# A change to a kernel

A Trainium2 kernel in raw Bass. Each change is traced through the code before it is run; then its result is given, and at the end why.

## The inputs

From the reference program:

~~~python
kernel_name = 'mk_gps_d2_gnn_r16_c5dbf4'
~~~

The reference program's inputs, by name, type and shape:

~~~text
x: float32 [625, 512]
src: int32 [20625]
dst: int32 [20625]
edge_attr_20: float32 [20625, 20]
edge_attr_4: float32 [20625, 4]
edge_weight: float32 [20625]
L0_gnn_W_l: float32 [512, 512]
L0_gnn_W_r: float32 [512, 512]
L0_gnn_b: float32 [512]
L0_mix_W_qkv: float32 [1536, 512]
L0_mix_W_proj: float32 [512, 512]
L0_mix_b_proj: float32 [512]
L0_ffn_r_w1: float32 [512, 128]
L0_ffn_r_b1: float32 [128]
L0_ffn_r_w2: float32 [128, 3]
L0_ffn_r_b2: float32 [3]
L0_ffn_wq0: float32 [512, 512]
L0_ffn_wk0: float32 [512, 512]
L0_ffn_wv0: float32 [512, 512]
L0_ffn_wo0: float32 [512, 512]
L0_ffn_wq1: float32 [512, 512]
L0_ffn_wk1: float32 [512, 256]
L0_ffn_wv1: float32 [512, 256]
L0_ffn_wo1: float32 [512, 512]
L0_ffn_wq2: float32 [512, 512]
L0_ffn_wk2: float32 [512, 64]
L0_ffn_wv2: float32 [512, 64]
L0_ffn_wo2: float32 [512, 512]
L1_gnn_w_in2f_s: float32 [128, 32]
L1_gnn_w_in2f_v: float32 [128, 32]
L1_gnn_W1: float32 [20, 32]
L1_gnn_b1: float32 [32]
L1_gnn_W2: float32 [32, 192]
L1_gnn_b2: float32 [192]
L1_gnn_w_f2o1_s: float32 [64, 128]
L1_gnn_w_f2o1_v: float32 [64, 128]
L1_gnn_w_f2o2_s: float32 [128, 128]
L1_gnn_w_f2o2_v: float32 [128, 128]
L1_mix_Wq: float32 [512, 512]
L1_mix_bq: float32 [512]
L1_mix_Wk: float32 [512, 512]
L1_mix_bk: float32 [512]
L1_mix_Wv: float32 [512, 512]
L1_mix_bv: float32 [512]
L1_mix_Wp: float32 [512, 512]
L1_mix_bp: float32 [512]
L1_ffn_positions: float32 [128, 512]
L1_ffn_scales: float32 [128]
L1_ffn_value_weight: float32 [128, 512, 512]
L1_ffn_out_W: float32 [512, 512]
L1_ffn_out_b: float32 [512]
~~~

## The kernel

This version passes the check below. Parts that the changes do not touch are left out, as marked.

~~~python
import concourse.bass as bass
import concourse.mybir as mybir
from contextlib import ExitStack
F32 = mybir.dt.float32
F32R = mybir.dt.float32r
BF16 = mybir.dt.bfloat16
F16 = mybir.dt.float16
I32 = mybir.dt.int32
ALU = mybir.AluOpType
ACT = mybir.ActivationFunctionType
AX = mybir.AxisListType
N = 625
D = 512
P = 125
T = N // P
K = D // 128
NT = 628
HN = NT // 2
E = 20625
ET = E // P
CH = 15
NCH = ET // CH
COUNT_CHUNKS = 2
COUNTS = -(-NCH // COUNT_CHUNKS)
COUNT_BANKS = 6
F_FIRST = 1
HALF = 313
FIELD = 4096.0
ROUND = 1.5 * 2.0 ** 35
CENTRE = FIELD / 2 - 1
GROUPS = 3
GT = 56
# ... lines 33 to 39 stand in the diff
EDGE_STEPS = 7
HOT_S = 3
R = 20
F = 32
# ... lines 44 to 61 left out
TILES = [(0, 1), (2, 3), (4,)]
CONTEXT = [("num", 0)]
for i in range(1, T):
    CONTEXT += [("num", i), ("ct", i - 1)]
# ... lines 66 to 72 stand in the diff
UNITS += [("mean", 0), ("hidden", 0), ("logits", 0)] + [(s, i) for s, n in (("xt1", T), ("q1", K), ("k1", K), ("v1", 3)) for i in range(n)]
ITEMS = HEADS * T
# ... lines 75 to 86 left out
UNITS += [(s, i) for s, n in (("xt2", T), ("hn", 2), ("q2", 3), ("k2", 3), ("qT2", T), ("v2", 3), ("kv2", 1)) for i in range(n)]
UNITS += [(s + "2", i) for s, i in CONTEXT] + [("proj2", i) for i in range(3)]
UNITS += [("os1", 0), ("ov1", 0), ("ov1", 1), ("ov1", 2), ("o2", 0), ("o2", 1), ("o2", 2)]
UNITS += [(s, i) for s, n in (("length", 1), ("xt3", T), ("dist", 1), ("outT", T), ("final", 3)) for i in range(n)]
# ... lines 91 to 103 stand in the diff
def splits(unit):
    return sum(u[0] in SPLIT for u in UNITS[:NUMBER[unit] + 1])
# ... lines 106 to 113 left out
def build(nc, A, out):
    with ExitStack() as ctx:
        def sb(name, shape, dt, scope=ctx):
            return scope.enter_context(nc.sbuf_tensor(name, shape, dt))
        def sem(name):
            return ctx.enter_context(nc.semaphore(name))
        X = sb("X", [P, T, D], F32)
        XN = sb("XN", [P, T, D], F32)
        XTh = sb("XTh", [128, K, NT], F32R)
        XTl = sb("XTl", [128, K, NT], F32R)
        with ExitStack() as s:
# ... lines 125 to 127 left out
            factor = sb("factor", [P, GROUPS * GT, 4], F32, s)
            b1c = sb("b1c", [GROUPS * F, 1], F32, s)
            W1d = sb("W1d", [GROUPS * R, GROUPS * F], F32, s)
            W2d = sb("W2d", [GROUPS * F + 1, GROUPS * 128], F32, s)
            W2h = sb("W2h", [GROUPS * F + 1, GROUPS * 128], F32R, s)
            W2l = sb("W2l", [GROUPS * F + 1, GROUPS * 128], F32R, s)
            soft = sb("soft", [GROUPS * F, 2, FT * P], F32, s)
            fields_b = sb("fields_b", [P, T - 2, 2, HALF], F32, s)
        with ExitStack() as s:
            RAW = sb("RAW", [128, 2, 2, K, D], F32, s)
            TS = sb("TS", [128, 4, 2, D], F32, s)
        with ExitStack() as s:
            sb("below_gat", [128, 3, K, D], F32, s)
            gatW = sb("gatW", [P, 3, CH, 128], F32, s)
        Wraw, Wh, Wl = ([None, None] for _ in range(3))
        for i in (1, 0):
            Wraw[i], Wh[i], Wl[i] = sb(f"Wraw{i}", [128, K, D], F32), sb(f"Wh{i}", [128, K, D], F32R), sb(f"Wl{i}", [128, K, D], F32R)
        rows = sb("rows", [P, 4, D], F32)
# ... lines 146 to 151 left out
        rdeg = sb("rdeg", [P, T], F32)
# ... lines 153 to 173 left out
        dstI = sb("dstI", [P, ET], I32)
        iota16 = sb("iota16", [P, NT], F16)
        PS = ctx.enter_context(nc.psum_tensor("PS", [128, 8, 512], F32))
        with ExitStack() as area:
# ... lines 178 to 196 stand in the diff
            with ExitStack() as s:
                VAh = sb("VAh", [P, T, PAIRS, VW], F32R, s)
                VAl = sb("VAl", [P, T, PAIRS, VW], F32R, s)
            with ExitStack() as s:
                XWh = sb("XWh", [P, T, D], F32R, s)
                XWl = sb("XWl", [P, T, D], F32R, s)
# ... lines 203 to 205 left out
                sig = sb("sig", [P, T, D], F32, s)
# ... lines 207 to 212 left out
        with ExitStack() as s:
            OTh = sb("OTh", [128, K, NT], F32R, s)
            OTl = sb("OTl", [128, K, NT], F32R, s)
# ... lines 216 to 287 left out
        rows_loaded = sem("rows_loaded")
        w_loaded = [sem(f"w_loaded{i}") for i in range(2)]
        w_split = sem("w_split")
        w_rounded = sem("w_rounded")
# ... lines 292 to 295 left out
        drained_v = sem("drained_v")
# ... lines 297 to 305 left out
        copied = sem("copied")
        added = sem("added")
        at_upper = sem("at_upper")
        at_ready = sem("at_ready")
        at_final = sem("at_final")
        raised = sem("raised")
        lowered = sem("lowered")
        sig_ready = sem("sig_ready")
# ... lines 314 to 327 left out
        f_inputs = sem("f_inputs")
        radial_loaded = [sem(f"radial_loaded{i}") for i in range(2)]
        f_first = sem("f_first")
        f_abs = sem("f_abs")
        f_exp = sem("f_exp")
        f_ln = sem("f_ln")
        f_relu = sem("f_relu")
        f_padded = sem("f_padded")
        f_hidden = sem("f_hidden")
        f_upper = sem("f_upper")
        f_lower = sem("f_lower")
        f_second = sem("f_second")
        f_scaled = sem("f_scaled")
        f_stored = [sem(f"f_stored{i}") for i in range(2)]
# ... lines 342 to 386 left out
        v_product = sem("v_product")
# ... lines 388 to 395 stand in the diff
            body(0, 0, 0)
# ... lines 397 to 432 left out
        def wait_drained(eng, unit):
            eng.wait_ge(drained_s if unit[0] in BY_SCALAR else drained_v, drains(unit))
        def move_rows(eng, dst, src, done):
            for r in ROW_PARTS:
                eng.dma_start(dst[r], src[r]).then_inc(done, 16)
# ... lines 438 to 441 left out
        def _(sp):
# ... lines 443 to 456 left out
            for i, n in ((2, "L1_mix_bq"), (3, "L1_mix_bk")):
                move_rows(sp, rows[:, i, :], A[n].rearrange("(a d) -> a d", a=1).to_broadcast([P, D]), rows_loaded)
            def load_weight(w):
                name = name_of(w)
                if name[:2] == "F_":
# ... lines 462 to 468 stand in the diff
                sp.dma_start(W1d[g * R:(g + 1) * R, g * F:(g + 1) * F], A["W1"]).then_inc(f_consts, 16)
                sp.dma_start(b1c[g * F:(g + 1) * F, :], A["b1"].rearrange("(p a) -> p a", a=1)).then_inc(f_consts, 16)
                sp.dma_start(W2d[g * F:(g + 1) * F, g * 128:(g + 1) * 128], A["W2"]).then_inc(f_consts, 16)
                sp.dma_start(W2d[GROUPS * F:GROUPS * F + 1, g * 128:(g + 1) * 128], A["b2"].rearrange("(a d) -> a d", a=1)).then_inc(f_consts, 16)
            move_rows(sp, cut[:], A["cut"], f_consts)
# ... lines 474 to 485 stand in the diff
                    for i, n in ((0, "L1_mix_bv"), (1, "L1_mix_bp")):
                        move_rows(sp, rows[:, i, :], A[n].rearrange("(a d) -> a d", a=1).to_broadcast([P, D]), rows2_loaded)
# ... lines 488 to 494 stand in the diff
                load_weight(w)
            sp.wait_ge(filled, NUMBER[("kv2", 0)] + 1)
            for i in range(2):
                sp.wait_ge(f_stored[i], LANDED * FPAIRS)
# ... lines 499 to 502 left out
            def v_load(m, parity):
                src = A["values"][bass.ds(2 * m, 2)].rearrange("a (p k) e -> p a k e", k=K)
                sp.dma_start(RAW[:, parity], src).then_inc(v_loaded[parity], 16)
            sp.wait_ge(w_split, WEIGHT["out_W"])
            sp.wait_ge(filled, NUMBER[("proj2", 2)] + 1)
# ... lines 508 to 517 left out
            sp.dma_start(scales[:], A["scales"].rearrange("(a b n) -> a b n", a=1, b=1).to_broadcast([P, 1, ANCHORS])).then_inc(anchors_loaded, 16)
# ... lines 519 to 529 left out
            sp.wait_ge(stored, LANDED * len(TILES))
        @block.gpsimd
        def _(pool):
# ... lines 533 to 540 left out
            g.iota(iotaI[:], pattern=[[1, NT]], base=0, channel_multiplier=0).then_inc(consts_zeroed, 1)
            pool.wait_ge(consts_zeroed, 2)
            g.affine_select(out=ident[:], in_=ident[:], compare_op=ALU.not_equal, fill=1.0, base=0,
                            pattern=[[-1, 128]], channel_multiplier=1).then_inc(consts_ready, 1)
# ... lines 545 to 554 stand in the diff
            g.tensor_copy(W2h[:], W2d[:]).then_inc(f_inputs, 1)
            g.tensor_tensor(factor[:, :, 0:4:3], cut[:].unsqueeze(2).to_broadcast([P, GROUPS * GT, 2]),
                            scalarY[:].unsqueeze(2).to_broadcast([P, GROUPS * GT, 2]), ALU.mult)
            g.tensor_scalar(factor[:, :, 1], cut[:], IS3, 1.0, ALU.mult, ALU.mult)
            g.tensor_copy(factor[:, :, 2], cut[:]).then_inc(f_inputs, 1)
            pool.wait_ge(f_inputs, 2)
            g.tensor_tensor(W2l[:], W2d[:], W2h[:].bitcast(F32), ALU.subtract).then_inc(f_inputs, 1)
            pool.wait_ge(hot_ready, NCH)
            split_weight(0)
            pool.wait_ge(f_padded, 1)
            for n in range(FSTEPS):
                pool.wait_ge(f_upper, n + 1)
# ... lines 567 to 577 stand in the diff
                    for m, tiles in enumerate(TILES):
                        j = slice(tiles[0], tiles[-1] + 1)
                        pool.wait_ge(sig_ready, m + 1)
                        g.tensor_tensor(XN[:, j], XN[:, j], sig[:, j], ALU.mult).then_inc(silu_step, 1)
                        pool.wait_ge(silu_step, m + 1)
                        g.tensor_tensor(X[:, j], X[:, j], XN[:, j], ALU.add).then_inc(x_silu, 1)
# ... lines 584 to 586 left out
            for i in range(ITEMS):
                pool.wait_ge(rinv_ready, i + 1)
                g.tensor_scalar(prob[:, i % 4, 0:N], prob[:, i % 4, 0:N], rinv[:, i:i + 1], 1.0,
                                ALU.mult, ALU.mult).then_inc(prob_ready, 1)
# ... lines 591 to 593 left out
            g.tensor_tensor(INs[:, :, 1], INr[:], INs[:, :, 0].bitcast(F32), ALU.subtract).then_inc(in_split, 1)
            split_weight(WEIGHT["L1_k"])
            pool.wait_ge(xn_ready, 3 * T)
            pool.wait_ge(rows2_loaded, 2 * LANDED)
            g.tensor_tensor(X[:], X[:], rows[:, 1:2, :].to_broadcast([P, T, D]), ALU.add).then_inc(x_bias2, 1)
            def gather(t):
                c, u = t // CH, t % CH
                if u == 0:
                    if c == 2:
                        pool.wait_ge(filled, NUMBER[("v2", 2)] + 1)
# ... lines 604 to 630 left out
            g.tensor_scalar(anchorm[:], anchors[:], -2.0, 1.0, ALU.mult, ALU.mult).then_inc(anchors_step, 1)
# ... lines 632 to 634 left out
            g.tensor_tensor(anchorl[:], anchorm[:], anchorh[:].bitcast(F32), ALU.subtract).then_inc(anchors_step, 1)
            def operand_lowers(m, parity, _):
                for j in range(OPERANDS):
                    pool.wait_ge(op_upper, OPERANDS * m + j + 1)
                    g.tensor_tensor(OPl[:, j], operand_source(j, parity), OPh[:, j].bitcast(F32), ALU.subtract).then_inc(op_lower, 1)
                if before(m, 1):
                    pool.wait_ge(xn_ready, 4 * T)
                    pool.wait_ge(rows3_loaded, LANDED)
                    g.tensor_tensor(X[:], X[:], rows[:, 2:3, :].to_broadcast([P, T, D]), ALU.add).then_inc(x_bias3, 1)
# ... lines 644 to 646 left out
        def _(act):
# ... lines 648 to 651 left out
            def upper(unit, dst, src, scale=1.0):
                a.activation(dst, src, ACT.Copy, scale=scale).then_inc(upper_ready, 1)
# ... lines 654 to 663 stand in the diff
                    wait_filled(u)
                    upper(u, XTh[:, :, tile_columns(j)], slot(u)[:, 0, 0:K * P].rearrange("p (k n) -> p k n", k=K))
# ... lines 666 to 668 left out
            def softplus(j):
                for i in range(2):
# ... lines 671 to 677 left out
                    a.activation(soft[:, i], z, ACT.Abs, bias=b1c[:, 0:1]).then_inc(f_abs, 1)
                    a.activation(hidden_h[:, n], z, ACT.Relu, bias=b1c[:, 0:1]).then_inc(f_relu, 1)
                    if j < FPAIRS - 1:
                        radial_load(act, n + 2, i)
                for i in range(2):
                    act.wait_ge(f_abs, 2 * j + i + 1)
                    a.activation(soft[:, i], soft[:, i], ACT.Exp, scale=-1.0).then_inc(f_exp, 1)
                for i in range(2):
                    act.wait_ge(f_exp, 2 * j + i + 1)
                    act.wait_ge(f_relu, 2 * j + i + 1)
                    a.activation(soft[:, i], soft[:, i], ACT.Ln, scale=0.5, bias=halfc[0:GROUPS * F, 0:1]).then_inc(f_ln, 1)
            for c in range(NCH):
                m = c // COUNT_CHUNKS
                if c == count_end(m):
                    for s in range(T):
                        n = T * m + s
                        act.wait_ge(counted, T * c + s + 1)
                        if m >= 2:
                            act.wait_ge(added, n - T + 1)
                        f = count_fields(m, s)
                        a.activation(f[:, 0, :], PS[0:P, count_bank(n), 0:HALF], ACT.Identity, bias=roundc[:, 1:2]).then_inc(copied, 1)
                        act.wait_ge(copied, n + 1)
                        a.activation(f[:, 1, :], f[:, 0, :], ACT.Identity, bias=roundc[:, 0:1]).then_inc(raised, 1)
                if c == NCH - 2:
                    weight_upper(0)
# ... lines 703 to 732 stand in the diff
                n_full[0] += 1
                act.wait_ge(value_ready, n_full[0])
                upper(unit, dst, src)
# ... lines 736 to 744 left out
            def context_upper(stage, dst):
                for j in range(T):
# ... lines 747 to 754 stand in the diff
                              lambda b: b[0:P, 0:len(tiles) * D].rearrange("p (t d) -> p t d", d=D))
            weight_upper(5)
            for m, tiles in enumerate(TILES):
                u = ("v0", m)
                wait_filled(u)
                if m == 0:
                    wait_filled(("agg", 2))
# ... lines 762 to 779 left out
            for part, n in ATTENTION:
# ... lines 781 to 793 left out
                if part == "probT":
                    turned = n
# ... lines 796 to 893 left out
        def _(dve):
            v = nc.vector
            step = [0]
            def link(ins):
                step[0] += 1
                ins.then_inc(vector_step, 1)
                dve.wait_ge(vector_step, step[0])
# ... lines 901 to 916 left out
            def wait_filled(unit):
                dve.wait_ge(filled, NUMBER[unit] + 1)
            def rest(unit, dst, value, upper_part, units=1):
                dve.wait_ge(upper_ready, splits(unit))
                v.tensor_tensor(dst, value, upper_part.bitcast(F32), ALU.subtract).then_inc(drained_v, units)
# ... lines 922 to 951 left out
            for c in range(NCH):
# ... lines 953 to 959 left out
                if c == count_end(m):
                    for s in range(T):
# ... lines 962 to 964 left out
                        if m == 0:
                            v.tensor_scalar(f[:, 1, :], f[:, 1, :], ROUND, None, ALU.subtract).then_inc(lowered, 1)
                            dve.wait_ge(lowered, n + 1)
                            v.tensor_tensor(f[:, 0, :], f[:, 0, :], f[:, 1, :], ALU.subtract).then_inc(added, 1)
                        else:
                            v.scalar_tensor_tensor(out=f[:, 0, :], in0=f[:, 1, :], scalar=ROUND, in1=f[:, 0, :],
                                                   op0=ALU.subtract, op1=ALU.subtract).then_inc(lowered, 1)
                            dve.wait_ge(added, n - T + 1)
# ... lines 973 to 975 left out
                            v.tensor_tensor(AT[:, s, 0, :], AT[:, s, 0, :], f[:, 0, :], ALU.subtract).then_inc(added, 1)
# ... lines 977 to 981 left out
                        v.tensor_tensor(hidden_h[:, n], hidden_h[:, n], soft[:, i], ALU.add).then_inc(f_hidden, 1)
# ... lines 983 to 1030 stand in the diff
                if len(valued) >= 3:
                    wait_drained(dve, valued[-3])
                valued.append(unit)
                return full[:, (len(valued) - 1) % 3]
            def value(unit, write, finish):
                buf = buffer_for(unit)
                wait_filled(unit)
# ... lines 1038 to 1041 left out
            def flush():
                while pend:
                    pend.pop(0)()
            def relu(unit, dst, up, rows_, cols, width):
                def view(buf):
                    return buf[0:rows_, 0:cols * width].rearrange("p (c n) -> p c n", c=cols)
                value(unit, lambda buf: v.tensor_scalar(view(buf), slot(unit)[0:rows_, 0:cols, 0:width], 0.0, DH ** -0.5,
                                                        ALU.max, ALU.add).then_inc(value_ready, 1),
# ... lines 1050 to 1055 stand in the diff
            flush()
            for m, tiles in enumerate(TILES):
                u, j = ("v0", m), slice(tiles[0], tiles[-1] + 1)
# ... lines 1059 to 1062 left out
            def blocks_rest(stage, kvh, kvl, zeroed):
# ... lines 1064 to 1074 left out
                ins.then_inc(drained_v, 1)
# ... lines 1076 to 1137 left out
                u, j = ("v1", m), slice(tiles[0], tiles[-1] + 1)
# ... lines 1139 to 1141 left out
            for i in range(ITEMS + LAG + 2):
# ... lines 1143 to 1153 left out
                _, head, turned = attention_steps(i - 1)
# ... lines 1155 to 1164 left out
                u, j = ("proj1", m), slice(tiles[0], tiles[-1] + 1)
# ... lines 1166 to 1404 left out
            for m, tiles in enumerate(TILES):
                u, j = ("final", m), slice(tiles[0], tiles[-1] + 1)
                wait_filled(u)
                v.tensor_tensor(X[:, j], slot(u)[0:P, 0:len(tiles), :], X[:, j], ALU.add).then_inc(drained_v, 1)
        @block.tensor
# ... lines 1410 to 1418 stand in the diff
                mm(dst, lh, rl, start=False, stop=False, skip_group_check=resumed)
                return mm(dst, ll, rh, start=False, stop=stop, skip_group_check=resumed)
            def finish(ins):
                ins.then_inc(filled, 1)
            def transposes(stage, xn_count, src=XN, interleaved=False):
                for j in range(T):
                    u = (stage, j)
                    begin(u)
                    if xn_count is not None:
                        pe.wait_ge(xn_ready, xn_count + j + 1)
                    for k in range(K):
# ... lines 1430 to 1436 stand in the diff
                    pe.wait_ge(w_split, w + 1)
                for i, t in enumerate(tiles):
                    if turned:
                        wait_drained(pe, (turned, t))
# ... lines 1441 to 1451 stand in the diff
                    begin(u)
                    if f == 0:
                        pe.wait_ge(w_split, w + 1)
                    c = slice(f * 128, (f + 1) * 128)
# ... lines 1456 to 1462 stand in the diff
            transposes("xt0", 0)
            wait_drained(pe, ("xt0", T - 1))
            def first_layer(j):
                for i in range(2):
                    n = 2 * j + i
                    pe.wait_ge(radial_loaded[i], 16 * (j + 1))
                    if j > 0:
                        pe.wait_ge(f_abs, n - 1)
                        pe.wait_ge(f_relu, n - 1)
                    mm(PS[0:GROUPS * F, 6 + i, 0:FT * P], W1d[:], radial[:, i], start=True, stop=True).then_inc(f_first, 1)
            for c in range(NCH):
                m, parity = c // COUNT_CHUNKS, c % 2
                pe.wait_ge(hot_ready, c + 1)
                for s in range(T):
                    n = T * m + s
                    if c == m * COUNT_CHUNKS and n >= COUNT_BANKS:
                        pe.wait_ge(copied, n - COUNT_BANKS + 1)
# ... lines 1480 to 1483 left out
                if c == F_FIRST:
# ... lines 1485 to 1504 stand in the diff
            for j in range(T):
                for s in range(T):
# ... lines 1507 to 1513 stand in the diff
                begin(u)
                for i, t in enumerate(tiles):
# ... lines 1516 to 1526 stand in the diff
                wait_drained(pe, ("k" + n, 2))
                wait_drained(pe, ("v" + n, 2))
                pe.wait_ge(v_padded, 1 if n == "0" else 2)
                for r in range(PAIRS):
                    c, i = slice(r * 128, (r + 1) * 128), r % 2 * VW
                    for t in range(T):
                        ins = product(slot(u)[:, r // 2, i:i + VW], (kh[:, t, c], kl[:, t, c]), (vh[:, t, r], vl[:, t, r]), t == 0, t == T - 1)
                finish(ins)
                bh, bl = kv
# ... lines 1536 to 1542 stand in the diff
                        if t == 0:
# ... lines 1544 to 1570 left out
            wait_drained(pe, ("hidden", 0))
# ... lines 1572 to 1580 stand in the diff
                    item = n
                    u, r, o = ("score", item), item // T // 2, 64 * (item // T % 2)
                    begin(u)
                    if item == 0:
                        wait_drained(pe, ("k1", K - 1))
# ... lines 1586 to 1602 left out
                if part == "probT":
                    turned = n
                    u = ("probT", turned)
                    begin(u)
                    pe.wait_ge(prob_ready, turned + 1)
                    for t in range(T):
                        dst = slot(u)[0:P, t // 4, (t % 4) * P:(t % 4 + 1) * P]
# ... lines 1610 to 1616 stand in the diff
                begin(u)
# ... lines 1618 to 1658 left out
            for m, tiles in enumerate(TILES):
# ... lines 1660 to 1664 left out
                for i, t in enumerate(tiles):
                    for c in range(4):
                        left, w = (os1T[:], out2_s) if c == 0 else (ov1T[:, c - 1], out2_v)
# ... lines 1668 to 1686 left out
            def duo_products(m, parity, _):
# ... lines 1688 to 1693 left out
                def added(n):
# ... lines 1695 to 1746 left out
def kernel(**inputs):
# ... lines 1748 to 1794 left out
    A = {n: nc.dram_tensor("in_" + n, x.shape, mb.dt.from_np(x.dtype), kind="ExternalInput").ap() for n, x in arrays.items()}
# ... lines 1796 to 1799 left out
~~~

## The check

Each version is built for the chip and then run in the instruction-level simulator with its race detector on. The run must end, and the outputs must be finite and agree with the reference within bounds. A version can fail by a data race, a semaphore race, a deadlock, NaN or inf, wrong values, a read of memory that it has not written, or a refusal by the build. The simulator fills memory that was never written with NaN and refuses most reads of bytes that still belong to an earlier tile.

## Change 1, to the kernel above

~~~diff
--- before.py
+++ after.py
@@ -33,7 +33,7 @@
 FT = 4
 FSTEPS = GT // FT
 FPAIRS = FSTEPS // 2
-SPLIT_AFTER = FPAIRS // 2
+HALVES = 2 * FSTEPS
 ROW_PARTS = (slice(0, 112), slice(112, P))
 LANDED = 16 * len(ROW_PARTS)
 F_CONSTS = 16 * 4 * GROUPS + 2 * LANDED
@@ -66,7 +66,7 @@
 CONTEXT += [("ct", T - 1)]
 CONTEXT_AND_ROWS = CONTEXT[:-1] + [("proj", 0)] + CONTEXT[-1:] + [("proj", 1), ("proj", 2)]
 UNITS = [(s, i) for s, n in (
-    ("xt0", T), ("xwl", 3), ("deg", 1), ("agg", 3), ("xwr", 3), ("q0", K), ("k0", 3), ("v0", 3), ("kv0", 1))
+    ("xt0", T), ("xwl", 3), ("deg", 1), ("agg", 3), ("q0", K), ("xwr", 3), ("k0", 3), ("v0", 3), ("kv0", 1))
     for i in range(n)]
 UNITS += [(s + "0", i) for s, i in CONTEXT_AND_ROWS]
 LAG = 2
@@ -91,13 +91,33 @@
 BY_SCALAR = {"score", "ov1"}
 SPLIT = {"xt0", "xwl", "q0", "k0", "v0", "kv0", "ct0", "xt1", "q1", "k1", "v1", "probT", "attn",
          "xt2", "k2", "v2", "qT2", "kv2", "ct2", "xt3", "outT"}
-WEIGHTS = [("L0_gnn_W_l", ("xwl", 2)), ("L0_gnn_W_r", ("xwr", 2)), ("L0_q", ("q0", K - 1)),
+WEIGHTS = [("L0_gnn_W_l", ("xwl", 2)), ("L0_q", ("q0", K - 1)), ("L0_gnn_W_r", ("xwr", 2)),
            ("L0_k", ("k0", 2)), ("L0_v", ("v0", 2)), ("L0_proj", ("proj0", 2)),
            ("F_q", ("q1", K - 1)), ("F_k", ("k1", K - 1)), ("F_v", ("v1", 2)), ("F_o", ("proj1", 2)),
            ("L1_q", ("q2", 2)), ("L1_k", ("k2", 2)), ("L1_v", ("v2", 2)), ("L1_p", ("proj2", 2)),
            ("out_W", ("final", 2))]
 NUMBER = {u: n for n, u in enumerate(UNITS)}
 WEIGHT = {n: i for i, (n, _) in enumerate(WEIGHTS)}
+SIDE = (0, 0, 1, 0, 1, 0, 0, 1, 0, 1, 0, 1, 0, 1, 0)
+LOADS = [SIDE[:w + 1].count(SIDE[w]) for w in range(len(WEIGHTS))]
+SHARER = [max((e for e in range(w) if SIDE[e] == SIDE[w]), default=None) for w in range(len(WEIGHTS))]
+BESIDE_FILTERS = [("xwl", t) for t in range(T)] + [("deg", t) for t in range(T)] + [("agg", t) for t in range(T)]
+HALVES_AFTER = (2, 4, 6, 9, 11, 12, 13, 14, 15, 16, 19, 22, 25, 28, 28)
+SLOT = {u: n % 4 for n, u in enumerate(UNITS)}
+for n in range(NUMBER[("xwl", 0)], NUMBER[("agg", 2)] + 1):
+    SLOT[UNITS[n]] = 3 - (n - NUMBER[("xwl", 0)]) % 2
+SLOT_USER = {u: max((e for e in range(n) if SLOT[UNITS[e]] == SLOT[u]), default=None) for n, u in enumerate(UNITS)}
+def unit_ending(stage, t):
+    if stage == "deg":
+        return ("deg", 0) if t == T - 1 else None
+    for m, tiles in enumerate(TILES):
+        if t == tiles[-1]:
+            return stage, m
+    return None
+def halves_beside(n):
+    return range(HALVES_AFTER[n - 1] if n else 0, HALVES_AFTER[n])
+def steps_freed(n):
+    return [h // 2 + 2 for h in halves_beside(n) if h % 2 and h // 2 + 2 < FSTEPS]
 def drains(unit):
     mine = unit[0] in BY_SCALAR
     return sum((u[0] in BY_SCALAR) == mine for u in UNITS[:NUMBER[unit] + 1])
@@ -178,19 +198,21 @@
             with ExitStack() as s:
                 hotS = sb("hotS", [P, 2, CH, N + 1], BF16, s)
                 hotD = sb("hotD", [P, 2, CH, HALF + 1], BF16, s)
-                srcI = sb("srcI", [P, ET], I32, s)
-                dstF = sb("dstF", [P, ET], F32, s)
-                dstHigh = sb("dstHigh", [P, ET], F32, s)
                 dstMod = sb("dstMod", [P, ET], F32, s)
                 dstWeight = sb("dstWeight", [P, ET], F32, s)
                 with ExitStack() as early:
                     iotaI = sb("iotaI", [P, NT], I32, early)
+                    srcI = sb("srcI", [P, ET], I32, early)
+                    dstF = sb("dstF", [P, ET], F32, early)
+                    dstHigh = sb("dstHigh", [P, ET], F32, early)
                 fields_a = sb("fields_a", [P, 2, 2, HALF], F32, s)
+                sb("below_AT", [P, 790 - 196], F32, s)
                 AT = sb("AT", [P, T, 2, HALF], F32, s)
                 hidden_h = sb("hidden_h", [GROUPS * F, FSTEPS, FT * P], F32, s)
             ATh = sb("ATh", [P, T, NT], F32R, area)
             ATl = sb("ATl", [P, T, NT], F32R, area)
             with ExitStack() as s:
+                sb("below_hT", [P, 2 * T * D], F32, s)
                 hTh = sb("hTh", [GROUPS * F + 1, 2, FT * P], F32R, s)
                 hTl = sb("hTl", [GROUPS * F + 1, 2, FT * P], F32R, s)
                 filt = sb("filt", [P, 2, FT, GROUPS * 128], F32, s)
@@ -388,8 +410,7 @@
         v_added = sem("v_added")
         stored = sem("stored")
         def slot(unit):
-            s = 2 * (NUMBER[unit] % 4)
-            return PS[:, s:s + 2, :]
+            return PS[:, 2 * SLOT[unit]:2 * SLOT[unit] + 2, :]
         def name_of(w):
             return WEIGHTS[w][0]
         def for_chunks(eng, body):
@@ -462,7 +483,7 @@
                     src = A["ffn"][bass.ds(option, 1), "qkvo".index(name[2])].rearrange("a (k p) n -> p (a k) n", p=128)
                 else:
                     src = A[name].rearrange("(k p) n -> p k n", p=128)
-                sp.dma_start(Wraw[w % 2][:], src).then_inc(w_loaded[w % 2], 16)
+                sp.dma_start(Wraw[SIDE[w]][:], src).then_inc(w_loaded[SIDE[w]], 16)
             load_weight(0)
             sp.wait_ge(f_zeroed, 2)
             for g in range(GROUPS):
@@ -474,12 +495,14 @@
             move_rows(sp, scalarY[:], A["scalar_y"], f_consts)
             for i in range(2):
                 radial_load(sp, i, i)
+            sp.wait_ge(w_split, SHARER[1] + 1)
+            load_weight(1)
             for n in range(FSTEPS):
                 i, g = n % 2, GROUPS * FT
                 sp.wait_ge(f_scaled, 2 * n + 2)
                 move_rows(sp, filters[:, n * g:(n + 1) * g, :], filt[:, i].rearrange("p s (g f) -> p (s g) f", f=128), f_stored[i])
-            load_weight(1)
-            for w in range(2, WEIGHT["out_W"]):
+            load_weight(2)
+            for w in range(3, WEIGHT["out_W"]):
                 if name_of(w) == "L1_k":
                     wait_drained(sp, ("proj1", 2))
                     sp.dma_start(INr[:], A["w_in"].rearrange("(k p) n -> p k n", p=128)).then_inc(in_loaded, 16)
@@ -488,7 +511,7 @@
                 if name_of(w) == "L1_p":
                     wait_drained(sp, ("hn", 1))
                     move_rows(sp, nodes.rearrange("(j p) f -> p j f", p=P), hnode[:], nodes_stored)
-                sp.wait_ge(w_split, w - 1)
+                sp.wait_ge(w_split, SHARER[w] + 1)
                 if name_of(w) == "F_q":
                     sp.wait_ge(chosen, 1)
                     option = sp.value_load(choice[0:1, 0:1], min_val=0, max_val=2)
@@ -545,10 +568,10 @@
             g.tensor_copy(iota16[:], iotaI[:]).then_inc(consts_ready, 1)
             def split_weight(w):
                 if w == WEIGHT["out_W"]:
-                    pool.wait_ge(w_loaded[w % 2], 16 * (w // 2 + 1))
-                    g.tensor_copy(Wh[w % 2][:], Wraw[w % 2][:]).then_inc(w_rounded, 1)
+                    pool.wait_ge(w_loaded[SIDE[w]], 16 * LOADS[w])
+                    g.tensor_copy(Wh[SIDE[w]][:], Wraw[SIDE[w]][:]).then_inc(w_rounded, 1)
                 pool.wait_ge(w_rounded, w + 1)
-                g.tensor_tensor(Wl[w % 2][:], Wraw[w % 2][:], Wh[w % 2][:].bitcast(F32), ALU.subtract).then_inc(w_split, 1)
+                g.tensor_tensor(Wl[SIDE[w]][:], Wraw[SIDE[w]][:], Wh[SIDE[w]][:].bitcast(F32), ALU.subtract).then_inc(w_split, 1)
             g.memset(W1d[:], 0.0).then_inc(f_zeroed, 1)
             g.memset(W2d[:], 0.0).then_inc(f_zeroed, 1)
             pool.wait_ge(f_consts, F_CONSTS)
@@ -567,11 +590,10 @@
                 if n >= 2:
                     pool.wait_ge(f_second, 2 * n - 2)
                 g.tensor_tensor(hTl[0:GROUPS * F, n % 2], hidden_h[:, n], hTh[0:GROUPS * F, n % 2].bitcast(F32), ALU.subtract).then_inc(f_lower, 1)
+            split_weight(1)
             pool.wait_ge(xn_ready, T)
             pool.wait_ge(rows_loaded, 4 * LANDED)
             g.tensor_tensor(X[:], X[:], rows[:, 1:2, :].to_broadcast([P, T, D]), ALU.add).then_inc(x_bias, 1)
-            pool.wait_ge(f_scaled, 2 * FSTEPS)
-            split_weight(1)
             for w in range(2, WEIGHT["F_v"] + 1):
                 if w == 4:
                     pool.wait_ge(x_bias, 1)
@@ -654,10 +676,10 @@
             def wait_filled(unit):
                 act.wait_ge(filled, NUMBER[unit] + 1)
             def weight_upper(w):
-                act.wait_ge(w_loaded[w % 2], 16 * (w // 2 + 1))
-                if w >= 2:
-                    wait_filled(WEIGHTS[w - 2][1])
-                a.activation(Wh[w % 2][:], Wraw[w % 2][:], ACT.Copy).then_inc(w_rounded, 1)
+                act.wait_ge(w_loaded[SIDE[w]], 16 * LOADS[w])
+                if SHARER[w] is not None:
+                    wait_filled(WEIGHTS[SHARER[w]][1])
+                a.activation(Wh[SIDE[w]][:], Wraw[SIDE[w]][:], ACT.Copy).then_inc(w_rounded, 1)
             def transposed_upper(stage):
                 for j in range(T):
                     u = (stage, j)
@@ -703,30 +725,26 @@
                 if pair_behind(c) is not None:
                     softplus(pair_behind(c))
             act.wait_ge(f_padded, 1)
-            for n in range(FSTEPS):
+            def hidden_upper(n):
                 act.wait_ge(f_hidden, n + 1)
                 if n >= 2:
                     act.wait_ge(f_second, 2 * n - 2)
                 a.activation(hTh[0:GROUPS * F, n % 2], hidden_h[:, n], ACT.Copy).then_inc(f_upper, 1)
-                if n == SPLIT_AFTER:
+            hidden_upper(0)
+            hidden_upper(1)
+            for n, (stage, t) in enumerate(BESIDE_FILTERS):
+                u = unit_ending(stage, t)
+                if stage == "xwl" and u:
+                    tiles = TILES[u[1]]
+                    wait_filled(u)
+                    upper(u, XWh[:, tiles[0]:tiles[-1] + 1], slot(u)[0:P, 0:len(tiles), :])
+                for step in steps_freed(n):
+                    hidden_upper(step)
+                if n == 1:
                     act.wait_ge(at_final, 1)
                     a.activation(ATh[:, :, 0:2 * HALF], AT[:].rearrange("p t h n -> p t (h n)"), ACT.Copy).then_inc(at_upper, 1)
-            for m, tiles in enumerate(TILES):
-                u = ("xwl", m)
-                if m == 0:
-                    act.wait_ge(f_scaled, 2 * FSTEPS)
+                if (stage, t) == ("deg", 0):
                     weight_upper(1)
-                    for i in range(2):
-                        act.wait_ge(f_stored[i], LANDED * FPAIRS)
-                wait_filled(u)
-                upper(u, XWh[:, tiles[0]:tiles[-1] + 1], slot(u)[0:P, 0:len(tiles), :])
-            weight_upper(2)
-            for m, tiles in enumerate(TILES):
-                j = slice(tiles[0], tiles[-1] + 1)
-                if m == 2:
-                    weight_upper(3)
-                wait_drained(act, ("xwr", m))
-                a.activation(sig[:, j], XN[:, j], ACT.Sigmoid).then_inc(sig_ready, 1)
             n_full = [0]
             def upper_of_full(unit, dst, view, buf=full):
                 src = view(buf[:, n_full[0] % 3])
@@ -747,8 +765,18 @@
                     u = ("ct" + stage, j)
                     wait_filled(u)
                     upper(u, dst[:, :, tile_columns(j)], slot(u)[:, 0, 0:K * P].rearrange("p (k n) -> p k n", k=K))
+            for i in range(2):
+                act.wait_ge(f_stored[i], LANDED * FPAIRS)
             for f in range(K):
                 upper_of_full(("q0", f), QTh[:, f], lambda b: b[:, 0:NT])
+                if f == 0:
+                    act.wait_ge(f_scaled, HALVES)
+                    weight_upper(2)
+            weight_upper(3)
+            for m, tiles in enumerate(TILES):
+                j = slice(tiles[0], tiles[-1] + 1)
+                wait_drained(act, ("xwr", m))
+                a.activation(sig[:, j], XN[:, j], ACT.Sigmoid).then_inc(sig_ready, 1)
             weight_upper(4)
             for m, tiles in enumerate(TILES):
                 upper_of_full(("k0", m), KEh[:, tiles[0]:tiles[-1] + 1],
@@ -983,48 +1011,49 @@
             dve.wait_ge(counted, T * NCH)
             v.memset(hTh[GROUPS * F:GROUPS * F + 1].bitcast(F32), 1.0)
             v.memset(hTl[GROUPS * F:GROUPS * F + 1].bitcast(F32), 0.0).then_inc(f_padded, 1)
-            dve.wait_ge(added, T * COUNTS)
-            v.tensor_scalar(AT[:, :, 0, :], AT[:, :, 0, :], CENTRE * COUNTS, None, ALU.add)
-            link(v.tensor_scalar(AT[:, :, 1, :], AT[:, :, 1, :], 1.0 / FIELD, None, ALU.mult))
-            v.memset(ATh[:, :, N + 1:NT].bitcast(F32), 0.0).then_inc(at_final, 1)
             dve.wait_ge(f_inputs, 3)
-            for n in range(FSTEPS):
-                i = n % 2
-                if n >= 2:
-                    dve.wait_ge(f_stored[i], LANDED * (n // 2))
-                for h in range(2):
-                    dve.wait_ge(f_second, 2 * n + h + 1)
-                    r = factor[:, (2 * n + h) * 2 * GROUPS:(2 * n + h + 1) * 2 * GROUPS, :].rearrange("p (s g) k -> p s (g k)", s=2)
-                    v.tensor_tensor(filt[:, i, 2 * h:2 * h + 2].rearrange("p s (m f) -> p s m f", f=F),
-                                    PS[0:P, 2 * h:2 * h + 2, 0:GROUPS * 128].rearrange("p s (m f) -> p s m f", f=F),
-                                    r.unsqueeze(3).to_broadcast([P, 2, 4 * GROUPS, F]), ALU.mult).then_inc(f_scaled, 1)
-            dve.wait_ge(at_upper, 1)
-            v.tensor_tensor(ATl[:, :, 0:2 * HALF], AT[:].rearrange("p t h n -> p t (h n)"),
-                            ATh[:, :, 0:2 * HALF].bitcast(F32), ALU.subtract).then_inc(at_ready, 1)
-            for m, tiles in enumerate(TILES):
-                u, j = ("xwl", m), slice(tiles[0], tiles[-1] + 1)
-                if m == 0:
-                    dve.wait_ge(at_ready, 1)
-                rest(u, XWl[:, j], slot(u)[0:P, 0:len(tiles), :], XWh[:, j])
-            u = ("deg", 0)
-            wait_filled(u)
-            link(v.tensor_scalar(rdeg[:], slot(u)[0:P, 0, 0:2 * T].rearrange("p (t c) -> p t c", c=2)[:, :, 0], 1.0, None, ALU.max))
-            v.reciprocal(rdeg[:], rdeg[:]).then_inc(drained_v, 1)
-            for m, tiles in enumerate(TILES):
-                u = ("agg", m)
-                wait_filled(u)
-                if m == 0:
-                    wait_drained(dve, ("deg", 0))
-                    dve.wait_ge(rows_loaded, 4 * LANDED)
-                for i, t in enumerate(tiles):
-                    ins = v.scalar_tensor_tensor(out=XN[:, t], in0=slot(u)[0:P, i, :], scalar=rdeg[:, t:t + 1],
-                                                 in1=rows[:, 0], op0=ALU.mult, op1=ALU.add)
-                ins.then_inc(drained_v, 1)
-            for m, tiles in enumerate(TILES):
-                u, j = ("xwr", m), slice(tiles[0], tiles[-1] + 1)
-                wait_filled(u)
-                wait_drained(dve, ("agg", m))
-                v.tensor_tensor(XN[:, j], slot(u)[0:P, 0:len(tiles), :], XN[:, j], ALU.add).then_inc(drained_v, 1)
+            def scale_half(q):
+                n, h = q // 2, q % 2
+                if n >= 2 and h == 0:
+                    dve.wait_ge(f_stored[n % 2], LANDED * (n // 2))
+                dve.wait_ge(f_second, q + 1)
+                r = factor[:, q * 2 * GROUPS:(q + 1) * 2 * GROUPS, :].rearrange("p (s g) k -> p s (g k)", s=2)
+                v.tensor_tensor(filt[:, n % 2, 2 * h:2 * h + 2].rearrange("p s (m f) -> p s m f", f=F),
+                                PS[0:P, 2 * h:2 * h + 2, 0:GROUPS * 128].rearrange("p s (m f) -> p s m f", f=F),
+                                r.unsqueeze(3).to_broadcast([P, 2, 4 * GROUPS, F]), ALU.mult).then_inc(f_scaled, 1)
+            for n, (stage, t) in enumerate(BESIDE_FILTERS):
+                u = unit_ending(stage, t)
+                if stage == "xwl" and u:
+                    tiles = TILES[u[1]]
+                    j = slice(tiles[0], tiles[-1] + 1)
+                    rest(u, XWl[:, j], slot(u)[0:P, 0:len(tiles), :], XWh[:, j])
+                if stage == "deg" and u:
+                    wait_filled(u)
+                    link(v.tensor_scalar(rdeg[:], slot(u)[0:P, 0, 0:2 * T].rearrange("p (t c) -> p t c", c=2)[:, :, 0], 1.0, None, ALU.max))
+                    v.reciprocal(rdeg[:], rdeg[:]).then_inc(drained_v, 1)
+                if stage == "agg" and u:
+                    tiles = TILES[u[1]]
+                    wait_filled(u)
+                    if u[1] == 0:
+                        wait_drained(dve, ("deg", 0))
+                        dve.wait_ge(rows_loaded, 4 * LANDED)
+                    for i, tile in enumerate(tiles):
+                        ins = v.scalar_tensor_tensor(out=XN[:, tile], in0=slot(u)[0:P, i, :], scalar=rdeg[:, tile:tile + 1],
+                                                     in1=rows[:, 0], op0=ALU.mult, op1=ALU.add)
+                    ins.then_inc(drained_v, 1)
+                for q in halves_beside(n):
+                    scale_half(q)
+                if n == 0:
+                    dve.wait_ge(added, T * COUNTS)
+                    v.tensor_scalar(AT[:, :, 0, :], AT[:, :, 0, :], CENTRE * COUNTS, None, ALU.add)
+                    link(v.tensor_scalar(AT[:, :, 1, :], AT[:, :, 1, :], 1.0 / FIELD, None, ALU.mult))
+                    v.memset(ATh[:, :, N + 1:NT].bitcast(F32), 0.0).then_inc(at_final, 1)
+                if n == 2:
+                    dve.wait_ge(at_upper, 1)
+                    v.tensor_tensor(ATl[:, :, 0:2 * HALF], AT[:].rearrange("p t h n -> p t (h n)"),
+                                    ATh[:, :, 0:2 * HALF].bitcast(F32), ALU.subtract).then_inc(at_ready, 1)
+            for i in range(2):
+                dve.wait_ge(f_stored[i], LANDED * FPAIRS)
             pend = []
             valued = []
             def buffer_for(unit):
@@ -1050,6 +1079,12 @@
                       lambda buf: rest(unit, dst, view(buf), up))
             for f in range(K):
                 relu(("q0", f), halves(QTl[:, f]), halves(QTh[:, f]), 128, 2, HN)
+            flush()
+            for m, tiles in enumerate(TILES):
+                u, j = ("xwr", m), slice(tiles[0], tiles[-1] + 1)
+                wait_filled(u)
+                wait_drained(dve, ("agg", m))
+                v.tensor_tensor(XN[:, j], slot(u)[0:P, 0:len(tiles), :], XN[:, j], ALU.add).then_inc(drained_v, 1)
             for m, tiles in enumerate(TILES):
                 j = slice(tiles[0], tiles[-1] + 1)
                 relu(("k0", m), KEl[:, j], KEh[:, j], P, len(tiles), D)
@@ -1410,9 +1445,8 @@
         def _(pe):
             mm = nc.tensor.matmul
             def begin(unit):
-                n = NUMBER[unit]
-                if n >= 4:
-                    wait_drained(pe, UNITS[n - 4])
+                if SLOT_USER[unit] is not None:
+                    wait_drained(pe, UNITS[SLOT_USER[unit]])
             def product(dst, left, right, start, stop, resumed=False):
                 (lh, ll), (rh, rl) = left, right
                 mm(dst, lh, rh, start=start, stop=False, skip_group_check=resumed)
@@ -1430,7 +1464,7 @@
                         c = slice(k, D, K) if interleaved else slice(k * 128, (k + 1) * 128)
                         ins = nc.tensor.transpose(slot(u)[:, 0, k * P:(k + 1) * P], src[:, j, c], ident[0:P, 0:P])
                     finish(ins)
-            def row_unit(stage, w, m, left, turned):
+            def row_unit(stage, w, m, left, turned, beside):
                 u, tiles = (stage, m), TILES[m]
                 begin(u)
                 if m == 0:
@@ -1441,11 +1475,14 @@
                     for k in range(K):
                         c = slice(t * P, (t + 1) * P)
                         ins = product(slot(u)[0:P, i, :], (left[0][:, k, c], left[1][:, k, c]),
-                                      (Wh[w % 2][:, k], Wl[w % 2][:, k]), k == 0, k == K - 1)
-                finish(ins)
-            def node_rows(stage, w, left=(XTh, XTl), turned=None):
+                                      (Wh[SIDE[w]][:, k], Wl[SIDE[w]][:, k]), k == 0, k == K - 1)
+                    if t == tiles[-1]:
+                        finish(ins)
+                    if beside:
+                        beside(stage, t)
+            def node_rows(stage, w, left=(XTh, XTl), turned=None, beside=None):
                 for m in range(len(TILES)):
-                    row_unit(stage, w, m, left, turned)
+                    row_unit(stage, w, m, left, turned, beside)
             def node_columns(stage, w):
                 for f in range(K):
                     u = (stage, f)
@@ -1456,7 +1493,7 @@
                     for h in range(2):
                         n = slice(h * HN, (h + 1) * HN)
                         for k in range(K):
-                            ins = product(slot(u)[:, h, 0:HN], (Wh[w % 2][:, k, c], Wl[w % 2][:, k, c]),
+                            ins = product(slot(u)[:, h, 0:HN], (Wh[SIDE[w]][:, k, c], Wl[SIDE[w]][:, k, c]),
                                           (XTh[:, k, n], XTl[:, k, n]), k == 0, k == K - 1)
                     finish(ins)
             pe.wait_ge(consts_ready, 2)
@@ -1485,20 +1522,23 @@
                     pe.wait_ge(f_consts, F_CONSTS)
                 if pair_behind(c) is not None:
                     first_layer(pair_behind(c))
-            pe.wait_ge(copied, T * COUNTS)
-            pe.wait_ge(f_inputs, 3)
-            pe.wait_ge(f_padded, 1)
-            for n in range(FSTEPS):
-                pe.wait_ge(f_lower, n + 1)
-                for h in range(2):
-                    if n:
-                        pe.wait_ge(f_scaled, 2 * n + h - 1)
+            def second_layer(stage, t):
+                for q in halves_beside(BESIDE_FILTERS.index((stage, t))):
+                    n, h = q // 2, q % 2
+                    if q == 0:
+                        pe.wait_ge(copied, T * COUNTS)
+                        pe.wait_ge(f_inputs, 3)
+                    if h == 0:
+                        pe.wait_ge(f_lower, n + 1)
+                    if q >= 2:
+                        pe.wait_ge(f_scaled, q - 1)
                     for b in (2 * h, 2 * h + 1):
                         c = tile_columns(b)
                         ins = product(PS[0:P, b, 0:GROUPS * 128], (hTh[:, n % 2, c], hTl[:, n % 2, c]), (W2h[:], W2l[:]), True, True)
                     ins.then_inc(f_second, 1)
-            pe.wait_ge(f_scaled, 2 * FSTEPS)
-            node_rows("xwl", 0)
+            pe.wait_ge(f_abs, FSTEPS)
+            pe.wait_ge(f_relu, FSTEPS)
+            node_rows("xwl", WEIGHT["L0_gnn_W_l"], beside=second_layer)
             u = ("deg", 0)
             begin(u)
             pe.wait_ge(at_ready, 1)
@@ -1507,7 +1547,9 @@
                     c = slice(j * P, (j + 1) * P)
                     mm(slot(u)[0:P, 0, 2 * j:2 * j + 2], ATh[:, s, c], onesr[0:P, 0:2], start=(s == 0), stop=False)
                     ins = mm(slot(u)[0:P, 0, 2 * j:2 * j + 2], ATl[:, s, c], onesr[0:P, 0:2], start=False, stop=(s == T - 1))
-            finish(ins)
+                if j == T - 1:
+                    finish(ins)
+                second_layer("deg", j)
             wait_drained(pe, ("xwl", 2))
             for m, tiles in enumerate(TILES):
                 u = ("agg", m)
@@ -1516,11 +1558,14 @@
                     for s in range(T):
                         c = slice(t * P, (t + 1) * P)
                         ins = product(slot(u)[0:P, i, :], (ATh[:, s, c], ATl[:, s, c]), (XWh[:, s], XWl[:, s]), s == 0, s == T - 1)
-                finish(ins)
-            node_rows("xwr", 1)
-            node_columns("q0", 2)
-            node_rows("k0", 3)
-            node_rows("v0", 4)
+                    if t == tiles[-1]:
+                        finish(ins)
+                    second_layer("agg", t)
+            pe.wait_ge(f_scaled, HALVES)
+            node_columns("q0", WEIGHT["L0_q"])
+            node_rows("xwr", WEIGHT["L0_gnn_W_r"])
+            node_rows("k0", WEIGHT["L0_k"])
+            node_rows("v0", WEIGHT["L0_v"])
             def linear_attention(n, kh, kl, vh, vl, qh, ql, kv, ctx):
                 u = ("kv" + n, 0)
                 begin(u)
@@ -1536,7 +1581,7 @@
                 for part, t in CONTEXT_AND_ROWS if n == "0" else CONTEXT:
                     u = (part + n, t)
                     if part == "proj":
-                        row_unit("proj0", 5, t, (OTh, OTl), "ct0")
+                        row_unit("proj0", WEIGHT["L0_proj"], t, (OTh, OTl), "ct0", None)
                         continue
                     begin(u)
                     if part == "num":
@@ -1572,9 +1617,9 @@
             finish(mm(slot(u)[0:1, 0, 0:3], hidden[:], logit_w[:], start=True, stop=True))
             transposes("xt1", T)
             wait_drained(pe, ("xt1", T - 1))
-            node_columns("q1", 6)
-            node_columns("k1", 7)
-            node_rows("v1", 8)
+            node_columns("q1", WEIGHT["F_q"])
+            node_columns("k1", WEIGHT["F_k"])
+            node_rows("v1", WEIGHT["F_v"])
             pe.wait_ge(pt_padded, 1)
             for part, n in ATTENTION:
                 if part == "score":
@@ -1610,7 +1655,7 @@
                         ins = nc.tensor.transpose(dst, prob[:, turned % 4, tile_columns(t)], ident[0:P, 0:P])
                     finish(ins)
             wait_drained(pe, ("attn", HEADS - 1))
-            node_rows("proj1", 9)
+            node_rows("proj1", WEIGHT["F_o"])
             transposes("xt2", 2 * T)
             for m, tiles in enumerate(((0, 1, 2, 3), (4,))):
                 u = ("hn", m)
~~~

### Trace

1. The hunks in order.
- Constants: `SPLIT_AFTER` goes, `HALVES = 2 * FSTEPS` = 28 comes.
- `UNITS` and `WEIGHTS`: q0 moves before xwr.
- New tables `SIDE`, `LOADS`, `SHARER`, `BESIDE_FILTERS` (15 entries), `HALVES_AFTER`, `SLOT`, `SLOT_USER`.
- SBUF: `srcI`, `dstF`, `dstHigh` go into `early`; paddings `below_AT` and `below_hT` are added.
- `slot` uses `SLOT`.
- SP: weight 1 is loaded before the filter stores, weight 2 after.
- Pool: `split_weight(1)` moves directly after the `f_lower` loop.
- ACT and DVE: the second filter layer is interleaved with xwl, deg and agg; xwr follows q0.
- PE: `second_layer` is called after each node tile; `begin` uses `SLOT_USER`.

2. PSUM slots. xwl0 is unit 5 and agg2 is unit 11, so slots run 3, 2, 3, 2, 3, 2, 3, which are banks 6-7 and 4-5. The second layer uses banks 0-3. Can xwl0 meet the first layer in banks 6 and 7? `pe.wait_ge(f_abs, FSTEPS)` and the same on `f_relu` cover both ACT readers, 14 increments each. Can xwl1 meet a count in banks 4-5? Half q=0 is issued after (xwl,0) and waits `copied, T * COUNTS`, before xwl1. q0 gets slots 0, 1, 2, 3; its first two sit behind `f_scaled, HALVES`, and its last two have agg1 and agg2 as `SLOT_USER`. The bank use closes.

3. Drain counting. `drains` counts in `UNITS` order. DVE drains xwl, deg, agg, then q0, `flush()`, xwr, k0, which is the new order. ACT's split order is xwl, q0, k0. The counts agree.

4. Could the interleaving deadlock? First trip: ACT runs `hidden_upper(0)` and `(1)`; PE issues q=0 and 1 after (xwl,0); `steps_freed(0)` = [2], waiting `f_second` 2. At n=3, halves 6, 7, 8 run: q=8 needs `f_lower` 5, step 4, which was freed at n=2 by h=5. At n=5, q=11 frees step 7, then `weight_upper(1)` waits xwl2, already filled. At n=12, h=23 frees step 13, and q=26 at n=13 needs `f_lower` 14. `split_weight(1)` comes after all 14 steps, and q0 after agg is the first PE use that needs it. DVE's `at_upper` wait at n=2 is met by ACT at n=1, after `at_final` from DVE's n=0. No cycle appears.

5. Buffer reuse in the filter layer. `hidden_upper(n)` waits `f_second` 2n-2, both halves of step n-2. Half q waits `f_scaled` q-1, the previous user of its bank pair. `scale_half` waits `f_stored` at h=0, LANDED * (n // 2). These close.

6. Weights. `SHARER[1]` = 0, so weight 1 goes to side 0 after `w_split` 1; `Wh[0]` is overwritten only after xwl2 is filled, and `Wl[0]` after `w_rounded` 2. Weight 2 is the first on side 1; SP loads it after the wait for `f_scaled` 28, when the filter constants are spent. `LOADS` gives 2 for weight 1 and 1 for weight 2. These close.

7. SBUF layout of `area`, in bytes from its base. The scopes printed give all the tensors down to `filt`, and each `s` scope releases its space on exit.
- First scope: `hotS` 2·15·626·2 = 37560; `hotD` 18840, to 56400; `dstMod` and `dstWeight` 660 each, to 57720. `early` is released, so `fields_a` is 57720-62728. `below_AT` is 594·4 = 2376, so `AT` starts at 65104 and ends at 77624; `hidden_h` follows.
- Second: `ATh` and `ATl` 12560 each, to 25120; `below_hT` 20480, to 45600; `hTh` and `hTl` 4000 each, to 53600; `filt` 2·4·384·4 = 12288, to 65888.
- Third: `XWh` and `XWl` are 25120-45600, exactly under `below_hT`.
So `filt` and `AT` share 65104-65888: 784 bytes, 196 floats. Rounding each tensor up to 32 bytes puts `AT` at 65184 and the end of `filt` at 65920, which still overlap.

8. Does any order keep that strip safe? It is `AT[:, 0, 0, 0:196]` against `filt[:, 1, 3, 188:384]`. The writer is `scale_half(3)`: n=1, h=1, `filt[:, 1, 2:4]`, all 384 columns. `HALVES_AFTER[1]` = 4, so DVE runs q=2 and 3 at trip n=1. The last DVE update of `AT` is at n=0. ACT reads `AT[:]` into `ATh` at its n=1, after `act.wait_ge(at_final, 1)`. DVE reads `AT[:]` again for `ATl` only at n=2, after `dve.wait_ge(at_upper, 1)`. `scale_half(3)` waits only `f_second` 4 (its h=1 has no store wait), and nothing on DVE before it waits for `at_upper`. ACT's upper of xwl0, on which DVE's `rest` depends, is issued before the `AT` read. Thus the DVE write and the ACT read have no order between them. The architecture page of the Trainium skill says the engines run in parallel and synchronise only through semaphores.

9. Could the values survive? Even if ACT read first, DVE's `ATl` at n=2 subtracts `ATh` from filter values in 196 columns, so the adjacency would also be wrong. The race is met first: it is in the access pair itself, in the first two trips.

10. Other overlaps, briefly. `fields_a` now covers `srcI`, `dstF` and `dstHigh`; their readers stand in left-out lines. `sig` lies past `XWl`, and ACT waits `f_scaled` and `f_stored` before it writes there.

11. Weighing: the slot, counter and weight schedules hold. The padding of 594 words leaves `AT` 784 bytes inside the second `filt` buffer while `AT` is live, with no semaphore between DVE's write and ACT's read. The race detector is expected to report this before the wrong adjacency reaches an output.

Verdict before the run: it fails with a data race (chance of passing: 4 in 100).

### Result

The version failed with a data race.

~~~text
RaceCondition: Single-core race (core 0)
READ(AT) without proper synchronization with prior op WRITE(filt) which is DVE instruction #467, but this READ is only synchronized with DVE instructions through #464.
Prior Instruction I-3156 : DVE TensorTensor wait:S[f_second]>=4 out=[dt.float32@filt_set+2304:[[3072, 125], [1, 768]]] in=[dt.float32@PS_set+1024:[[4096, 125], [512, 2], [1, 384]], dt.float32@factor_set+72:[[672, 125], [1, 24], [0, 32]]] op=AluOpType.mult  update:S[f_scaled]++1
Current Instruction I-1456 : ACT Activation wait:S[at_final]>=1 out=[dt.float32r@ATh_set:[[3140, 125], [628, 5], [1, 626]]] in=[dt.float32@AT_set:[[3130, 125], [1, 3130]], 0, 1, 0] func=ActivationFunctionType.Copy  update:S[at_upper]++1
~~~

## Trying a fix

Steps 7 and 8 found it: DVE #467, waiting `f_second` 4, is `scale_half(3)`, and the `AT` read at `at_final` 1 is synchronised only through #464. `below_AT` must supply 784 bytes more, so 790 floats; ordering this one read would leave the later `ATl` read wrong.

~~~diff
--- before.py
+++ after.py
@@ -207,5 +207,5 @@
                     dstHigh = sb("dstHigh", [P, ET], F32, early)
                 fields_a = sb("fields_a", [P, 2, 2, HALF], F32, s)
-                sb("below_AT", [P, 790 - 196], F32, s)
+                sb("below_AT", [P, 790], F32, s)
                 AT = sb("AT", [P, T, 2, HALF], F32, s)
                 hidden_h = sb("hidden_h", [GROUPS * F, FSTEPS, FT * P], F32, s)
~~~

With 790 floats `AT` starts at byte 65888, where `filt` ends; with tensors rounded to 32 bytes it starts at 65952 against 65920. Thus neither `AT` nor `hidden_h` above it meets `filt`. `hidden_h` moves up by 784 bytes, so the space total or an overlap with tensors in left-out lines is the new risk. A second race behind the first is possible, but the printed waits close the slots, weights and filter buffers. Chance of passing: 92 in 100.

The patched version was refused by the build.

~~~text
AssertionError: ran out of SBUF while allocating tensor hidden_h (dt.float32[96, 14, 500]); need 28000B, have 27448B (base=201896, top=229344)
  line 1842, in kernel: build(nc, A, out)
  line 211, in build: hidden_h = sb("hidden_h", [GROUPS * F, FSTEPS, FT * P], F32, s)
  line 137, in sb: return scope.enter_context(nc.sbuf_tensor(name, shape, dt))
~~~

### A second try, on top of the first

The first cause holds, but its patch fell short: the build stops before any run, because 790 floats leave `hidden_h` 27448 of its 28000 bytes. `AT` 12520, `hidden_h` 28000 and the 65888 below them make 106408 bytes against 105856, so padding cannot part `filt` from `AT`. The 594 floats can return and the shared bytes be parted in time. Only odd steps' second halves write them, first `scale_half(3)` at n=1. DVE therefore has to wait for `at_upper`, form `ATl` and wait for `at_ready` before the halves of n=1. ACT can serve that: its n=1 trip needs xwl0 filled, `f_second` 4 and `at_final`. PE reaches q=3 with `f_scaled` 2, which DVE's n=0 trip supplies.

~~~diff
--- before.py
+++ after.py
@@ -207,5 +207,5 @@
                     dstHigh = sb("dstHigh", [P, ET], F32, early)
                 fields_a = sb("fields_a", [P, 2, 2, HALF], F32, s)
-                sb("below_AT", [P, 790], F32, s)
+                sb("below_AT", [P, 790 - 196], F32, s)
                 AT = sb("AT", [P, T, 2, HALF], F32, s)
                 hidden_h = sb("hidden_h", [GROUPS * F, FSTEPS, FT * P], F32, s)
@@ -1042,4 +1042,9 @@
                                                      in1=rows[:, 0], op0=ALU.mult, op1=ALU.add)
                     ins.then_inc(drained_v, 1)
+                if n == 1:
+                    dve.wait_ge(at_upper, 1)
+                    v.tensor_tensor(ATl[:, :, 0:2 * HALF], AT[:].rearrange("p t h n -> p t (h n)"),
+                                    ATh[:, :, 0:2 * HALF].bitcast(F32), ALU.subtract).then_inc(at_ready, 1)
+                    dve.wait_ge(at_ready, 1)
                 for q in halves_beside(n):
                     scale_half(q)
@@ -1049,8 +1054,4 @@
                     link(v.tensor_scalar(AT[:, :, 1, :], AT[:, :, 1, :], 1.0 / FIELD, None, ALU.mult))
                     v.memset(ATh[:, :, N + 1:NT].bitcast(F32), 0.0).then_inc(at_final, 1)
-                if n == 2:
-                    dve.wait_ge(at_upper, 1)
-                    v.tensor_tensor(ATl[:, :, 0:2 * HALF], AT[:].rearrange("p t h n -> p t (h n)"),
-                                    ATh[:, :, 0:2 * HALF].bitcast(F32), ALU.subtract).then_inc(at_ready, 1)
             for i in range(2):
                 dve.wait_ge(f_stored[i], LANDED * FPAIRS)
~~~

Every reader of `AT` now finishes before `scale_half(3)` writes the strip: ACT's through `at_upper`, DVE's through `at_ready`. The layout is again the one that built. The new risk is a cycle at n=1, but nothing ACT needs before `at_upper` depends on DVE's halves 2 and 3, and the semaphore totals do not change. A later fault that the race hid remains possible, mainly in tensors placed by left-out lines. Chance of passing: 85 in 100.

The patched version passed the check.

The run confirms that the earlier `ATl` split with its two waits removes the race and that no cycle arises; the patched version was not run on a chip. The patch cures the fault: both reads of `AT` precede `scale_half(3)`. It gives up running halves 2 and 3 on DVE beside ACT's copy of `AT` into `ATh`; the `ATl` split runs on DVE itself. That DVE has to wait "before the halves of n=1" is too strong: `scale_half(2)` writes `filt[:, 1, 0:2]`, bytes 59744-62816 of `area`, which end below `AT`, so only half 3 has to follow the two reads. Whether the `at_ready` wait was needed was not tested alone.

## Why change 1 failed

The rule comes from the message and the code: a read must be ordered with a write of the same bytes. Before the change space protected these lines: without `below_hT`, `filt` lay at 33120-45408 of `area`, and `AT` began at 64708. In the failing version the values are wrong whoever wins the race, so the kernel would be wrong on a chip too.

The trace in hindsight. The forecast was right, and steps 7 and 8 decided it; their sums recount. Step 9's second effect, a wrong `ATl`, follows from the code but was not run; in the patched version the bytes still meet, but both reads come before the overwrite. Of the waits in step 4 the patch moved only `at_upper`, from n=2 to n=1, and no deadlock followed. Step 10 leaves the readers of `srcI`, `dstF` and `dstHigh` to left-out lines; the patched version keeps that placement.

To carry over. When a change interleaves phases whose tensors share SBUF through scopes and padding, add up the byte ranges of every pair now live together, and for each overlap find the order, here through `at_upper` for ACT's read and `at_ready` for DVE's own, that puts every use of the old contents before the first new write.
